# A change to a kernel

A Trainium2 kernel in raw Bass. Each change is traced through the code before it is run; then its result is given, and at the end why.

## The inputs

From the reference program:

~~~python
kernel_name = 'mk_gnn_preln_d4_gnn_r32_9c6296'
~~~

The reference program's inputs, by name, type and shape:

~~~text
x: float32 [3125, 128]
src: int32 [50000]
dst: int32 [50000]
edge_attr_16: float32 [50000, 16]
edge_attr_4: float32 [50000, 4]
edge_attr_8: float32 [50000, 8]
node_type_4: int32 [3125]
L1_gnn_W1: float32 [160, 128]
L1_gnn_b1: float32 [128]
L1_gnn_W2: float32 [128, 128]
L1_gnn_b2: float32 [128]
L2_gnn_W_l: float32 [128, 128]
L2_gnn_b_l: float32 [128]
L2_gnn_W_r: float32 [128, 128]
L2_gnn_b_r: float32 [128]
L2_gnn_att: float32 [4, 32]
L2_gnn_bias: float32 [128]
L3_gnn_W_up_s: float32 [32, 32]
L3_gnn_W_up_v: float32 [32, 32]
L3_gnn_W_r1: float32 [8, 8]
L3_gnn_W_r2: float32 [8, 128]
L3_gnn_W_dn_s: float32 [64, 64]
L3_gnn_W_dn_v: float32 [64, 32]
L3_gnn_W_sk_s: float32 [4, 32, 64]
L3_gnn_W_sk_v: float32 [4, 32, 32]
~~~

## The kernel

This version passes the check below. Parts that the changes do not touch are left out, as marked.

~~~python
from contextlib import ExitStack
import concourse.bass as bass
from concourse import mybir
F32 = mybir.dt.float32
BF16 = mybir.dt.bfloat16
I32 = mybir.dt.int32
F32R = mybir.dt.float32r
ALU = mybir.AluOpType
ACT = mybir.ActivationFunctionType
AX = mybir.AxisListType.X
P = 128
NODES, D = 3125, 128
EDGES = 50000
NBLK = -(-NODES // P)
NPAD = NBLK * P
NT = -(-EDGES // P)
NV = NT + NBLK - 1
VB = 5
NB = NV // VB
DEPTH = 3
SB = 4
NS = -(-NV // SB)
CHUNKS = 5
CB = NBLK // CHUNKS
PEEL = 5
LAST = ((NB - 1) % DEPTH, (NB - 1) // DEPTH)
VG = -(-NV // P)
VW = VG * P
HEADS, C = 4, 32
# ... lines 30 to 45 left out
SUBW = 16
SUBS = NPAD // SUBW
PER_BLK = P // SUBW
SPAN = 32
SLOTS = SUBS + -(-NT // SPAN) - 1
OVER = SLOTS - SUBS
# ... lines 52 to 63 stand in the diff
HW = D + 2
SA = 17
GRP = 7
NSRC = 448
# ... lines 68 to 70 left out
VPG = P // 8
RG = -(-NV // VPG)
ROWS_RING = 5
GROUPS = ((0, 0, 64), (0, 64, 128), (1, 0, 64), (1, 64, 128), (2, 0, 64), (2, 64, 96), (2, 96, 128), (3, 0, NV - 3 * P))
# ... lines 75 to 81 stand in the diff
    with ctx:
        def sb(name, shape, dt=F32):
            return ctx.enter_context(nc.sbuf_tensor(name, shape, dt))
        def sem(name):
# ... lines 86 to 104 left out
        HB = place("HB", [P, NBLK * HW])
        H = HB[:, 0:NBLK * D].rearrange("p (b d) -> p b d", b=NBLK)
# ... lines 107 to 112 left out
        AT = place("AT", [P, ROWS, NV + 1])
        EI = place("EI", [P, 5, VW])
# ... lines 115 to 118 left out
        OH = place("OH", [P, DEPTH, VB, P])
        dst_rows = place("dst_rows", [P, VG, 3, P])
        invalid_neg = place("invalid_neg", [P, VG, P])
        begins = place("begins", [P, 4 * NT + 600])
        low_sums = sb("low_sums", [P, 2, HW])
        sum_words = low_sums[0:1, 0, 0:NS].bitcast(I32)
        node_of_row = sb("node_of_row", [P, OBLK, NBLK])
        jumps = sb("jumps", [P, OVER])
        src_idx = sb("src_idx", [P, NV + 1], I32)
        gather_idx = sb("gather_idx", [P, DEPTH, VB], I32)
        block_words = sb("block_words", [1, NB], I32)
# ... lines 130 to 134 left out
        zeros_b = sb("zeros_b", [P, KEYS], BF16)
        stv = sb("stv", [P, 8, GA])
        stvi = sb("stvi", [P, GA], I32)
        bv = sb("bv", [P, GA])
        small = sb("small", [P, 8, NBLK])
# ... lines 140 to 144 left out
        means = sb("means", [P, NBLK, 32])
# ... lines 146 to 148 left out
        rowi = begins[0:1, 0:2 * NT + 600].bitcast(I32)
        rowf = begins[0:1, 2 * NT + 600:4 * NT + 600]
# ... lines 151 to 159 left out
        PS = ctx.enter_context(nc.psum_tensor("PS", [P, 8, 512], F32))
        PSF = PS[:, :, :].rearrange("p a b -> p (a b)")
        def view(t, offset, dims, parts=P, dt=None):
            t, at = t if isinstance(t, tuple) else (t, 0)
            width = 1
            for n in t.shape[1:]:
                width *= n
            return bass.AP(t, offset + at, [[width, parts]] + [list(d) for d in dims])
        def adj(slot):
            return lambda c, m: exact((RX, slot * ABLK + c * m), [[1, m]])
# ... lines 170 to 172 left out
        H0 = view(HB, 0, [[HW, NBLK], [1, HW]])
# ... lines 174 to 176 left out
        assert HIGH0_AT + NPAD <= 7680 and (NBLK - IN_AT) * D + OBLK * 2 * HW <= 4 * NT + 600
        def high(p, c):
            return (AT, PART1_AT + c * D) if p else (SCR, HIGH0_AT + c * D)
        def low(p, c):
            if p == 0:
                return HB, c * HW
            return (AT, PART1_AT + (NBLK + c) * D) if c < IN_AT else (begins, (c - IN_AT) * D)
        def over_sums(j):
            return begins, (NBLK - IN_AT) * D + j * 2 * HW
        def sel_tile(m):
            return EI, m % SEL_RING * P
        def exact(at, dims, parts=P):
            tensor, offset = at
            name = [n for n, u in (("HB", HB), ("RX", RX), ("SCR", SCR), ("AT", AT), ("EI", EI), ("G", G), ("begins", begins)) if u is tensor][0]
            return bass.AP(ALL_R, SIZES[name][0] + offset, [[ALL_W, parts]] + [list(d) for d in dims])
        def both(p, c, w):
            first, second = (high(p, c), low(p, c)) if p else (low(p, c), high(p, c))
            gap = exact(second, [[1, 1]]).offset - exact(first, [[1, 1]]).offset
# ... lines 195 to 197 left out
        scratch = zeros_b[:, 0:2 * D].bitcast(F32)
        KS = view(OH, 0, [[NVA + 1, 2], [1, NVA + 1]])
        WORD_AT = RING * ABLK
# ... lines 201 to 209 stand in the diff
        assert all((m * 171 >> 12) == m // (RING * PER_BLK) for m in range(SUBS))
        def wide(at, n):
            return exact((RX, 0), [[WIDE, NBLK], [1, 64 * SUBW]])[:, :, bass.ds(at, n)]
# ... lines 213 to 216 left out
            return view(G, g * 2 * P, [[1, 2 * P]])
        def key_hot(v):
            r = v % HOTS
# ... lines 220 to 227 stand in the diff
            nodes = list(range(NBLK)) if i % 2 else list(range(NBLK - 1, -1, -1))
            for b in list(range(NBLK, SBLK)) + nodes:
                n = len(STEPS)
# ... lines 231 to 238 left out
                slot = holds.index(b)
                used[slot] = n
                STEPS.append((i, b, slot, fetch, last))
        N_STEP = len(STEPS)
        ROWS_OF = [P if b < SBLK - 1 else SLOTS * SUBW - b * P for b in range(SBLK)]
        stored = lambda r: len(range(r, SBLK, RING))
        SPREAD = FULL - FIRST
        BATCH_OF = [list(range(NB * (n - FIRST) // SPREAD, NB * (n + 1 - FIRST) // SPREAD)) if FIRST <= n < FULL else [] for n in range(N_STEP)]
        assert sum(BATCH_OF, []) == list(range(NB))
# ... lines 248 to 258 left out
        assert 2 * NSRC + LA <= 1280
# ... lines 260 to 274 left out
        def fill_copy(f):
            g, j = FILLS[f]
            n = 1 if j == 1 else 4
            if j < 2:
                w = P
                dst = view(EI, 4 * j * VW + g * P, [[VW, n], [1, w]])
# ... lines 281 to 294 left out
        assert GROUPED_AT <= DEPTH * VB * (D + P) - 4 * VB * LA
# ... lines 296 to 330 left out
        SIZE = [min(SB, NV - SB * j) for j in range(NS)]
# ... lines 332 to 362 left out
        static = lambda i, at, n, step=1: view(HB, STATIC_AT + i * ROW_W + at, [[step, n]], 4)
# ... lines 364 to 374 left out
        assert HM_AT + 2 * SPECIES * 2 * P <= SH * (NV + 1)
        SKIP_STEP = 3
        assert SKIP_STEP * (NBLK + 1) < NB - DEPTH
        KEPT = 20
        def skip_sum(b):
            return view(AT, (SH + 4) * (NV + 1) + b * OUTW, [[1, OUTW]]) if b < KEPT else view(HB, (b - KEPT) * OUTW, [[1, OUTW]])
        assert KEPT * OUTW <= (ROWS - SH - 4) * (NV + 1)
        def bc(ap_tensor, offset, dims, parts=P):
            return view(ap_tensor, offset, dims, parts)
        S = {}
        def s(name):
            if name not in S:
                S[name] = sem(name)
            return S[name]
        block = ctx.enter_context(nc.Block())
        def batches(eng, body):
            for k in range(NB):
                body(k, k % DEPTH, k // DEPTH)
        uses = lambda p: (NB - 1 - p) // DEPTH + 1
# ... lines 394 to 399 left out
        def gate(eng):
            eng.sem_inc(s("gates_passed"))
# ... lines 402 to 412 left out
        def _(sp):
# ... lines 414 to 420 left out
            sp.dma_start(rowi[:, 2 * NT:2 * NT + VW], block_of_visit.rearrange("g v -> (g v)").rearrange("(o n) -> o n", o=1)).then_inc(s("blocks_in"), 16)
# ... lines 422 to 429 left out
                             view(RX, 20 * P + g * P // 2, [[1, P // 2]]).bitcast(mybir.dt.int16)).then_inc(s("near_stored"), 16)
            for g in range(2, VG):
                store_radial_rows(g)
# ... lines 433 to 439 stand in the diff
            for r in range(RING):
                sp.wait_ge(s(f"block_moved{r}"), 16 * stored(r))
            sp.wait_ge(s("vectors_moved"), 16)
            for n, (i, b, slot, fetch, last) in enumerate(STEPS):
# ... lines 444 to 446 left out
                if fetch:
                    sp.wait_ge(s("block_summed"), last + 1)
                    m = NBLK * ROWS_OF[b]
                    sp.dma_start(exact((RX, slot * ABLK), [[1, m]]).bitcast(F32), adjacency[b][:, 0:m]).then_inc(s(f"block_moved{slot}"), 16)
# ... lines 451 to 457 left out
            sp.wait_ge(s("attrs_summed"), NB)
            sp.dma_start(view(AT, SPECIES_AT + NPAD + SPECIES * OUTW, [[1, VW]], 1).bitcast(I32),
                         block_of_visit.rearrange("g v -> (g v)").rearrange("(o n) -> o n", o=1)).then_inc(s("blocks_in"), 16)
            for i in range(2):
# ... lines 462 to 466 left out
                if i == 0:
                    sp.wait_ge(s("attrs_summed"), NB)
# ... lines 469 to 474 left out
                    for k in range(NS + DEPTH):
# ... lines 476 to 480 left out
                        if k >= DEPTH:
                            n = k - DEPTH
                            slot, w = n % ROWS_RING, SIZE[n] * D
                            sp.wait_ge(s(f"score_gathered{slot}"), 16 * SB * (n // ROWS_RING) + 16 * SIZE[n])
                            sp.dma_start(gathered_rows[:, n * SB * D:n * SB * D + w], score_rows(slot).rearrange("p a b -> p (a b)")[:, 0:w]).then_inc(s(f"rows_stored{slot}"), 16)
# ... lines 486 to 496 left out
                if i == 1:
                    def load_hidden(k, p, m):
                        if late(k, DEPTH):
                            sp.wait_ge(s("conv_weights_made"), k - DEPTH + 1)
                        sp.dma_start(bc(SCR, CH_AT + p * P, [[1, P]], 8 * VB),
                                     radial_hidden[bass.ds(k * 8 * VB, 8 * VB), :]).then_inc(s(f"hidden_back{p}"), 16)
# ... lines 503 to 511 left out
        def _(pool):
# ... lines 513 to 515 left out
            pool.iota(stvi[:], pattern=[[P, GA]], base=0, channel_multiplier=1).then_inc(s("constants_made"), 1)
# ... lines 517 to 519 left out
            pool.memset(AT[:, 16:17, :], 1.0).then_inc(s("constants_made"), 1)
            pool.iota(iota_h[:, 0:NSRC], pattern=[[1, NSRC]], base=1, channel_multiplier=0).then_inc(s("constants_made"), 1)
            pool.iota(iota_h[:, NSRC:NSRC + P], pattern=[[1, P]], base=0, channel_multiplier=0).then_inc(s("constants_made"), 1)
            pool.memset(zeros_b[:], 0.0).then_inc(s("constants_made"), 1)
# ... lines 524 to 529 stand in the diff
                pool.indirect_dma_start(built_ids(g), None, edge_ids, at).then_inc(s("built_ids_in"), 16)
            pool.wait_ge(s("tiles_found"), 1)
            for g in range(VG):
                at = bass.IndirectOffsetOnAxis(ap=tvi[:, g:g + 1], axis=0)
                pool.indirect_dma_start(id_rows(g), None, edge_ids, at).then_inc(s("ids_in"), 16)
            for g in range(VG):
                at = bass.IndirectOffsetOnAxis(ap=tvi[:, g:g + 1], axis=0)
                if g >= 2:
# ... lines 538 to 543 stand in the diff
            for k in range(NS):
                i, m = k % ROWS_RING, k // ROWS_RING
                if k >= ROWS_RING:
                    pool.wait_ge(s("z_read"), k - ROWS_RING + 1)
                    pool.wait_ge(s(f"rows_stored{i}"), 16 * m)
                for q in range(SIZE[k]):
                    v = SB * k + q
                    pool.indirect_dma_start(score_rows(i)[:, q], None, tables[0],
                                            bass.IndirectOffsetOnAxis(ap=src_idx[:, v:v + 1], axis=0)).then_inc(s(f"score_gathered{i}"), 16)
            pool.wait_ge(s("species_loaded"), 32)
            pool.tensor_copy(view(AT, SPECIES_AT, [[1, NPAD]]), view(AT, SPECIES_AT, [[1, NPAD]]).bitcast(I32)).then_inc(s("species_ready"), 1)
            for i, name in ((1, "conv"),):
                pool.wait_ge(s("table_written"), written(i + 1))
                def gather(k, p, m):
# ... lines 558 to 562 left out
                    for q in range(VB):
                        pool.indirect_dma_start(G[:, p, q, :], None, tables[i],
                                                bass.IndirectOffsetOnAxis(ap=gather_idx[:, p, q:q + 1], axis=0)
# ... lines 566 to 568 left out
        def _(act):
            load_all(act)
            def deviation(n):
                act.wait_ge(s("var_ready"), n + 1)
                act.activation(small[:, 4, :], small[:, 3, :], ACT.Sqrt).then_inc(s("std_ready"), 1)
            def norm_part(n):
# ... lines 575 to 578 left out
                for b in range(4 * ACT_GROUPS):
                    ins = act.activation(to[:, b, :], X[:, b, :], ACT.Relu, bias=small[:, 2, b:b + 1], scale=small[:, 5, b:b + 1])
                    if b % 4 == 3:
                        ins.then_inc(s("normed_act"), 1)
            def copy_idx(name, k, p, m):
# ... lines 584 to 586 left out
                act.copy(gather_idx[:, p, :], src_idx[:, bass.ds(VB * k, VB)]).then_inc(s(f"{name}_idx_ready"), 1)
            def copy_fills(first, last):
                for f in range(first, last):
                    act.wait_ge(s("fill_turned"), f + 1)
                    dst, src = fill_copy(f)
                    act.copy(dst, src).then_inc(s("fill_copied_act"), 1)
            act.wait_ge(s("constants_made"), 11)
            copy_fills(0, KINDS_AT)
            for g in range(GA):
# ... lines 596 to 608 stand in the diff
                act.wait_ge(s("means_turned"), g + 1)
                act.copy(view(SCR, g * 512, [[1, w]], 32), PS[0:32, 4 + g % 2, 0:w]).then_inc(s("mt_ready"), 1)
            def copy_picked(g):
                act.wait_ge(s("mt_ready"), 7 + g)
                act.wait_ge(s("src_means_picked"), g + 2)
                act.copy(view(SCR, g * NSRC, [[1, NSRC]], 16), PS[0:16, 6 + g % 2, 0:NSRC]).then_inc(s("mt_ready"), 1)
            def dst_hot(k):
# ... lines 616 to 618 left out
                act.copy(attr_parts(p)[:, :, 0:16], view(AT, VB * k, [[1, VB], [NV + 1, 16]]))
                for q in range(VB):
                    ins = act.activation(OHD(p)[:, q], iota[:], ACT.Abs, bias=view(EI, 3 * VW + VB * k + q, [[1, 1]]), scale=-1.0)
                ins = act.activation(hot_src(p, VB - 1), iota_h[:, 0:NSRC], ACT.Abs, bias=view(EI, 2 * VW + VB * k + VB - 1, [[1, 1]]), scale=-1.0)
# ... lines 623 to 626 left out
            def copy_low(n):
# ... lines 628 to 632 left out
                act.copy(low_sums[0:ROWS_OF[b], n % 2, 0:w], PS[0:ROWS_OF[b], n % 2, 0:w]).then_inc(s("low_copied"), 1)
            def select_over(n):
                i, b = STEPS[n][0:2]
                u = n - OBLK * (i + 1)
                if u >= 2:
                    act.wait_ge(s("block_summed"), (u - 2) // NBLK * SBLK + OBLK + (u - 2) % NBLK + 1)
                for j in range(OBLK):
                    tile = view(sel_tile(OBLK * u + j), 0, [[1, P]])
                    act.activation(tile, iota[:], ACT.Abs, bias=node_of_row[:, j, b:b + 1], scale=-1.0).then_inc(s("sel_made"), 1)
                    act.wait_ge(s("sel_made"), 2 * (OBLK * u + j) + 1)
                    act.activation(exact(sel_tile(OBLK * u + j), [[1, P]]), tile, ACT.Relu, bias=1.0, scale=-1.0).then_inc(s("sel_made"), 1)
            act.wait_ge(s("near_stored"), 16 * VG)
            for j in range(SLOTS // 2):
                word = act.value_load(pair_words[0:1, j:j + 1], min_val=0, max_val=(RING * PER_BLK + OVER) << 16)
                act.wait_ge(s("visit_built"), (word & 1023) + 1)
                b = 2 * j // PER_BLK
                if 2 * j % PER_BLK == 0 and RING <= b < NBLK:
                    act.wait_ge(s(f"block_moved{b % RING}"), 16 * (b // RING))
                for q in range(2):
# ... lines 652 to 660 stand in the diff
                    if STEPS[n + 1][1] < NBLK:
                        select_over(n + 1)
                    if n + 1 == FIRST:
# ... lines 664 to 682 left out
            def sum_one_hot(j):
# ... lines 684 to 687 left out
                for q in range(n):
                    ins = act.activation(hot[:, q], iota[:], ACT.Abs, bias=view(EI, 3 * VW + v + q, [[1, 1]]), scale=-1.0)
# ... lines 690 to 695 left out
                act.copy(view(*padded(j), [[PAD, n], [HEADS, 2], [1, HEADS]]), view(HT, v * HEADS, [[HEADS, n], [MS_AT, 2], [1, HEADS]]))
# ... lines 697 to 731 left out
            def weights_and_hot(k, p):
                act.wait_ge(s("conv_weights_made"), k + 1)
                act.copy(bc(SCR, W_AT + p * VB * P, [[1, VB * P]]), bc(PS, 5 * 512, [[1, VB * P]])).then_inc(s("conv_weights"), 1)
# ... lines 735 to 764 left out
        def _(dve):
            steps = [0]
            def done(ins):
                steps[0] += 1
                ins.then_inc(s("dve_step"), 1)
                dve.wait_ge(s("dve_step"), steps[0])
# ... lines 771 to 778 left out
            def norm(n):
# ... lines 780 to 788 left out
                dve.tensor_scalar(small[:, 3, :], mean_var[:, :, 1], LN_EPS, None, ALU.add).then_inc(s("var_ready"), 1)
                dve.wait_ge(s("std_ready"), n + 1)
                done(dve.reciprocal(small[:, 5, :], small[:, 4, :]))
                dve.scalar_tensor_tensor(small[:, 2, :], mean_var[:, :, 0], -1.0, small[:, 5, :], ALU.mult, ALU.mult).then_inc(s("norm_scales"), 1)
# ... lines 793 to 820 left out
            cmp = view(HB, 0, [[NT, GA + 2], [1, NT]])
            crossed = view(HB, 2820, [[OVER, 2], [1, OVER]])
            begun = view(HB, 2860, [[OVER, 2], [1, OVER]])
            per_part = lambda i, n, w: view(stv, i * GA, [[1, n], [0, w]])
            done(dve.tensor_tensor(jumps[:], view(PS, 3 * 512 + SPAN - 1, [[SPAN, OVER]]), iota[:, 1:1 + OVER], ALU.add))
            dve.tensor_tensor(begun, view(jumps, 0, [[0, 2], [1, OVER]]), view(bv, 0, [[1, 2], [0, OVER]]), ALU.is_equal)
            done(dve.tensor_tensor(crossed, view(jumps, 0, [[0, 2], [1, OVER]]), view(bv, 0, [[1, 2], [0, OVER]]), ALU.is_le))
            dve.tensor_reduce(stv[:, 6, 0:2], begun, AX, ALU.add)
            done(dve.tensor_reduce(stv[:, 1, 0:2], crossed, AX, ALU.add))
            dve.tensor_tensor(cmp[:, 0:GA], view(PS, 2 * 512, [[0, GA], [1, NT]]), view(bv, 0, [[1, GA], [0, NT]]), ALU.is_lt)
            done(dve.tensor_tensor(stv[:, 2, 0:2], bv[:, 0:2], stv[:, 1, 0:2], ALU.subtract))
# ... lines 832 to 835 left out
            done(dve.scalar_tensor_tensor(turn, turn, -float(RING * PER_BLK), stv[:, 2, 0:2], ALU.mult, ALU.add))
            done(dve.tensor_tensor(stv[:, 3, 0:2], stv[:, 1, 0:2], turn, ALU.subtract))
            done(dve.tensor_scalar(stv[:, 3, 0:2], stv[:, 3, 0:2], float(RING * PER_BLK - 1), None, ALU.add))
            done(dve.tensor_tensor(stv[:, 6, 0:2], stv[:, 6, 0:2], stv[:, 3, 0:2], ALU.mult))
            done(dve.tensor_tensor(stv[:, 6, 0:2], stv[:, 6, 0:2], turn, ALU.add))
            done(dve.tensor_tensor(cmp[:, GA:GA + 2], view(PS, 3 * 512, [[0, 2], [1, NT]]), per_part(2, 2, NT), ALU.is_le))
            done(dve.tensor_scalar(stv[:, 1, 0:2], stv[:, 1, 0:2], float(SPAN), float(SPAN), ALU.mult, ALU.add))
            done(dve.tensor_tensor(stv[:, 1, 0:2], stv[:, 1, 0:2], stv[:, 2, 0:2], ALU.add))
            dve.tensor_reduce(view(stv, 0, [[1, GA]]), cmp[:, 0:GA], AX, ALU.add)
            done(dve.tensor_reduce(stv[:, 4, 0:2], cmp[:, GA:GA + 2], AX, ALU.add))
# ... lines 846 to 848 left out
            done(dve.tensor_tensor(stv[:, 3, :], bv[:], stv[:, 0, :], ALU.subtract))
            done(dve.tensor_scalar(stv[:, 3, :], stv[:, 3, :], float(SUBS - 1), None, ALU.min))
# ... lines 851 to 853 left out
            done(dve.tensor_scalar(stv[:, 4, :].bitcast(I32), stvi[:], SPAN.bit_length() - 1, None, ALU.arith_shift_right))
            done(dve.tensor_copy(stv[:, 4, :], stv[:, 4, :].bitcast(I32)))
            done(dve.tensor_tensor(stv[:, 4, :], stv[:, 4, :], stv[:, 3, :], ALU.add))
            dve.tensor_scalar(stv[:, 2, 0:2], stv[:, 2, 0:2], float(NVA), None, ALU.min).then_inc(s("merge_found"), 1)
# ... lines 858 to 863 left out
            done(dve.tensor_tensor(tv[:, 3, :], tv[:, 0, :], tv[:, 2, :], ALU.subtract))
            done(dve.tensor_scalar(tv[:, 4, :], tv[:, 3, :], float(NBLK - 1), None, ALU.min))
            dve.tensor_scalar(tv[:, 5, :], tv[:, 4, :], -float(P), None, ALU.mult).then_inc(s("blocks_ready"), 1)
# ... lines 867 to 883 stand in the diff
            key_word = lambda i: view(HB, i * GA * P, [[P, GA], [1, P]])
            dve.tensor_scalar(key_word(0).bitcast(I32), ids_of(0), 3, SUBW * 32 - SUBW, ALU.logical_shift_right, ALU.bitwise_and)
            dve.tensor_scalar(key_word(1).bitcast(I32), ids_of(1), SUBW - 1, None, ALU.bitwise_and)
            done(dve.tensor_scalar(key_word(2).bitcast(I32), ids_of(1), 4, None, ALU.logical_shift_right))
            done(dve.tensor_tensor(key_word(0).bitcast(I32), key_word(0).bitcast(I32), key_word(1).bitcast(I32), ALU.bitwise_or))
            dve.tensor_scalar(key_word(1).bitcast(I32), ids_of(0), P - 1, None, ALU.bitwise_and)
# ... lines 890 to 892 left out
            for g in range(GA):
                dve.scalar_tensor_tensor(key_rows(g)[:, 0:P], view(HB, (2 * GA + g) * P, [[1, P]]), stv[:, 3, g:g + 1], view(HB, g * P, [[1, P]]),
                                         ALU.is_equal, ALU.mult).then_inc(s("keys_ready"), 1)
            dve.wait_ge(s("keys_ready"), GA)
            dve.wait_ge(s("blocks_in"), 16)
            B0 = 2 * NT
            done(dve.tensor_copy(block_words[:], view(begins, B0, [[VB, NB]], 1).bitcast(I32)))
            for q in range(1, VB):
                done(dve.tensor_scalar(rowi[:, 0:NB], view(begins, B0 + q, [[VB, NB]], 1).bitcast(I32), 5 * q, None, ALU.logical_shift_left))
                done(dve.tensor_tensor(block_words[:], block_words[:], rowi[:, 0:NB], ALU.bitwise_or))
# ... lines 903 to 906 left out
            kind_word = lambda i: view(HB, i * VG * P, [[P, VG], [1, P]])
# ... lines 908 to 923 left out
            dve.tensor_scalar(invalid_neg[:], vb, 1.0, BIG, ALU.subtract, ALU.mult)
# ... lines 925 to 930 left out
            dve.tensor_copy(src_idx[:], EI[:, 0, 0:NV + 1]).then_inc(s("idx_made"), 1)
            dve.wait_ge(s("constants_made"), 8)
            def one_hot(dst, kind, k):
                return dve.tensor_tensor(dst, view(iota, 0, [[0, VB], [1, P]]), view(EI, kind * VW + VB * k, [[1, VB], [0, P]]), ALU.is_equal)
            dve.wait_ge(s("constants_made"), 10)
            dve.wait_ge(s("keys_copied"), GA)
            for i in range(2):
                dve.wait_ge(s(f"radial_rows_stored{i}"), 32)
            for v in range(NVA):
                if v >= HOTS:
                    dve.wait_ge(s("visit_built"), v - HOTS + 1)
                dve.tensor_scalar(src_hot(v), iota_h[:, NSRC:NSRC + P], KS[:, 1, v:v + 1], None, ALU.is_equal)
                dve.tensor_scalar(key_hot(v), iota_h[:, 0:KEYS], KS[:, 0, v:v + 1], None, ALU.is_equal).then_inc(s("visit_hot"), 1)
            dve.wait_ge(s("normed_act"), ACT_GROUPS)
            sixteenth, rest, over_rows = stv[:, 7, 0:2], stv[:, 5, 1:2], stv[:, 6, 0:2]
            over_sub = view(SCR, HIGH0_AT, [[1, OVER]])
            in_slot = view(SCR, HIGH0_AT + 16, [[OVER, 2], [1, OVER]])
            done(dve.tensor_tensor(over_sub, jumps[:], iota[:, 1:1 + OVER], ALU.subtract))
            done(dve.tensor_scalar(rest, stv[:, 5, 0:1], -float(SUBW), bv[:, 0:1], ALU.mult, ALU.add))
            done(dve.tensor_scalar(sixteenth, iota[:, 0:2], float(PER_BLK), stv[:, 5, 0:1], ALU.mult, ALU.add))
            done(dve.tensor_tensor(in_slot, view(iota, 0, [[0, 2], [1, OVER]]), per_part(7, 2, OVER), ALU.is_equal))
            done(dve.tensor_tensor(in_slot, in_slot, view(SCR, HIGH0_AT, [[0, 2], [1, OVER]]), ALU.mult))
            done(dve.tensor_reduce(over_rows, in_slot, AX, ALU.add))
            done(dve.tensor_scalar(over_rows, over_rows, float(SUBW), rest, ALU.mult, ALU.add))
            for j in range(OBLK):
                done(dve.tensor_scalar(node_of_row[:, j], iota[:, 0:NBLK], -float(P), over_rows[:, j:j + 1], ALU.mult, ALU.add))
            high0, low0 = exact((SCR, HIGH0_AT), [[D, NBLK], [1, D]]), exact((HB, 0), [[HW, NBLK], [1, D]])
            dve.memset(exact((SCR, HIGH0_AT + NBLK * D), [[1, 2]]).bitcast(F32), 0.0)
            dve.memset(exact((HB, D), [[HW, NBLK], [1, HW - D]]).bitcast(F32), 1.0)
            for j in range(OBLK):
                dve.memset(exact(over_sums(j), [[1, 2 * HW]]).bitcast(F32), 0.0)
            dve.tensor_copy(high0, H0[:, :, 0:D])
# ... lines 963 to 969 stand in the diff
            def attr_batch(k):
                p = k % 2
                if k >= 2:
# ... lines 973 to 980 left out
                def src_hot_of(q):
                    return dve.tensor_scalar(hot_src(p, q), iota_h[:, 0:NSRC], view(EI, 2 * VW + VB * k + q, [[1, 1]]), None, ALU.is_equal)
                dve.tensor_tensor(view(G, GROUP_AT, [[GRP, VB], [1, GRP]]), view(iota, 0, [[0, VB], [1, GRP]]),
                                  view(EI, VW + VB * k, [[1, VB], [0, GRP]]), ALU.is_equal)
                split = mark(dve.tensor_scalar(half(HIGH_AT).bitcast(I32), attrs(SA).bitcast(I32), 12, 12, ALU.logical_shift_right,
                                               ALU.logical_shift_left))
                src_hot_of(0)
                dve.wait_ge(s("dve_step"), split)
                split = mark(dve.tensor_tensor(half(LOW_AT), attrs(SA), half(HIGH_AT), ALU.subtract))
                dve.tensor_tensor(into(0), member, by_group(HIGH_AT), ALU.mult)
                dve.wait_ge(s("dst_hot"), 2 * k + 1)
                left_made = mark(dve.tensor_tensor(left, attrs(16), part16(0), ALU.subtract))
# ... lines 993 to 997 left out
                left_made = mark(dve.tensor_tensor(left, left, part16(1), ALU.subtract))
# ... lines 999 to 1002 left out
            def split_sums(n):
# ... lines 1004 to 1014 left out
                dve.tensor_tensor(exact((tensor, at + w), [[1, D]], m), scratch[0:m], exact((tensor, at), [[1, D]], m).bitcast(F32),
                                  ALU.subtract).then_inc(s("over_split"), 1)
                dve.wait_ge(s("over_split"), OBLK * i + b - NBLK + 1)
            def update_node(n):
                i, b = STEPS[n][0:2]
                w = HW if i == 0 else D
                u = n - OBLK * (i + 1)
# ... lines 1022 to 1025 left out
                if i == 0:
                    done(dve.tensor_scalar(small[:, 1, b:b + 1], lower[:, D:D + 1], 1.0, None, ALU.max))
                    dve.tensor_scalar(no_edges[:, b:b + 1], lower[:, D:D + 1], 0.5, None, ALU.is_lt)
                    done(dve.reciprocal(degree, small[:, 1, b:b + 1]))
# ... lines 1030 to 1036 left out
                if i < LAYERS - 1:
                    added = mark(added)
                    dve.wait_ge(s("dve_step"), split)
                    dve.tensor_tensor(exact(low(1 - p, b), [[1, D]]), scratch, part(high(1 - p, b)), ALU.subtract).then_inc(s("block_updated"), 1)
# ... lines 1041 to 1046 left out
            def attr_means():
                dve.wait_ge(s("attrs_summed"), NB)
# ... lines 1049 to 1057 left out
                dve.tensor_tensor(means[:, :, 16:32], means[:, :, 16:32], view(inv_deg, NBLK, [[1, NBLK], [0, 16]]), ALU.mult).then_inc(s("means_ready"), 1)
# ... lines 1059 to 1098 left out
            for g in range(7):
# ... lines 1100 to 1103 left out
                if (4 * g + w) // CB > 4 * g // CB:
                    dve.wait_ge(s("xl_copied"), g + 1)
                    dve.memset(small[:, 6, :], 0.0).then_inc(s("table_ready"), 1)
# ... lines 1107 to 1114 left out
            def hot_by_dst(k):
# ... lines 1116 to 1119 left out
                dve.tensor_scalar(view(OH, k % DEPTH * VB * P, [[1, w]]), near(k % DEPTH)[:, 0:w], tv[:, 0, 0:1], None, ALU.is_equal).then_inc(s("z_hot"), 1)
# ... lines 1121 to 1181 left out
            def pack_words():
# ... lines 1183 to 1185 left out
                shifted = view(AT, at + VW, [[1, NS]], 1).bitcast(I32)
# ... lines 1187 to 1191 left out
                dve.memset(small[:, 6, :], 0.0).then_inc(s("sum_words_made"), 1)
            def scan_visits(i):
                g, p0, p1 = GROUPS[i]
                n = p1 - p0
                masked = rows_of(HB, p0, n, 0, [[P, HEADS], [1, P]])
                flat = lambda t, at, step=1: rows_of(t, p0, n, at + (HEADS * P - 1 if step < 0 else 0), [[step, HEADS * P]])
# ... lines 1198 to 1204 left out
                dve.tensor_copy(rows_of(HT, p0, n, END_AT + 4, [[1, 4]]), rows_of(HB, p0, n, SUF_AT, [[P, 4]])).then_inc(s("to_turn"), 1)
# ... lines 1206 to 1225 left out
            def take_carries(i):
# ... lines 1227 to 1237 left out
                dve.memset(small[:, 6, :], 0.0).then_inc(s("to_turn"), 1)
# ... lines 1239 to 1248 left out
            def place_maxima(i):
                g, p0, p1 = GROUPS[i]
                n, v0 = p1 - p0, STARTS[i]
                if i:
# ... lines 1253 to 1255 left out
                    dve.tensor_tensor(dif, view(PS, Z_PS + 12, [[1, HEADS]]), dif, ALU.subtract).then_inc(s("turned_read"), 1)
                    dve.wait_ge(s("turned_read"), 5 * i + 5)
                    dve.tensor_scalar(arg, dif, view(AT, KEEP_AT + i, [[1, 1]]), None, ALU.mult).then_inc(s("maxima_placed"), 1)
                else:
                    dve.sem_inc(s("turned_read"))
                m = view(HT, MS_AT + v0 * HEADS, [[HEADS, n], [1, HEADS]])
                dve.tensor_tensor(m, m, view(EI, 4 * VW + v0, [[1, n], [0, HEADS]]), ALU.mult).then_inc(s("maxima_placed"), 1)
            def rescale(i):
# ... lines 1264 to 1274 left out
                dve.tensor_tensor(both[:, HEADS:8], both[:, HEADS:8], view(AT, ARG_AT, [[1, HEADS]]), ALU.subtract).then_inc(s("rescaled"), 1)
# ... lines 1276 to 1309 left out
            dve.tensor_tensor(old, old, node_max[:], ALU.subtract).then_inc(s("self_below_max"), 1)
# ... lines 1311 to 1334 left out
            for g in range(7):
# ... lines 1336 to 1339 left out
                if (4 * g + w // P) // CB > 4 * g // CB:
                    dve.wait_ge(s("up_copied"), g // 2 + 1)
                    dve.wait_ge(s("up_copied_act"), (g + 1) // 2)
                    dve.memset(small[:, 6, g:g + 1], 0.0).then_inc(s("table_ready"), 1)
# ... lines 1344 to 1408 left out
            dve.memset(small[:, 7, :], 0.0).then_inc(s("messages_summed"), 1)
            for b in range(NBLK):
                dve.wait_ge(s("update_made"), b + 1)
                dve.scalar_tensor_tensor(view(SCR, b * OUTW, [[1, OUTW]]), PS[:, 4 + b % 4, 0:OUTW], 0.5 * 32.0 ** -0.5, skip_sum(b), ALU.mult, ALU.add).then_inc(s("update_copied"), 1)
                if b + 1 in [b1 for b0, b1 in END_PARTS]:
                    dve.wait_ge(s("update_copied"), b + 1)
                    dve.memset(small[:, 7, :], 0.0).then_inc(s("update_ready"), 1)
# ... lines 1416 to 1427 left out
        def _(pe):
# ... lines 1429 to 1448 left out
            for g in range(GA):
# ... lines 1450 to 1458 left out
            def turn_fills(first, last):
                for f in range(first, last):
# ... lines 1461 to 1463 left out
                    if f == KINDS_AT:
                        pe.wait_ge(s("kinds_ready"), 1)
                        pe.wait_ge(s("keys_copied"), GA)
# ... lines 1467 to 1478 left out
            pe.wait_ge(s("words_made"), 1)
            for g in range(GA):
                pe.wait_ge(s("keys_ready"), g + 1)
                if g >= 4:
                    pe.wait_ge(s("keys_copied"), g - 3)
                for j in range(2):
# ... lines 1485 to 1498 stand in the diff
                word = pe.value_load(block_words[0:1, k:k + 1])
                pe.wait_ge(s("attrs_hot"), k + 1)
                pe.wait_ge(s("dst_hot"), 2 * k + 2)
                for q in range(VB):
                    for j in range(PARTS_L):
                        pe.matmul(PS[0:LA, 2, 0:NSRC], grouped(p, j)[:, q * LA:(q + 1) * LA], hot_src(p, q),
                                  start=False, stop=False, skip_group_check=True)
                for q in range(VB):
                    b = (word >> (5 * q)) & 31
                    ins = pe.matmul(PSF[:, bass.ds(b * DSLOT + 4 * 512, 48)], OHD(p)[:, q], attr_parts(p)[:, q],
                                    start=False, stop=False, skip_group_check=True)
                ins.then_inc(s("attrs_summed"), 1)
            def turn_means(g):
# ... lines 1512 to 1514 left out
                for b in range(w):
                    ins = pe.transpose(PS[0:32, 4 + g % 2, b * P:(b + 1) * P], means[:, 4 * g + b, :], ident[:])
                ins.then_inc(s("means_turned"), 1)
            def pick_means(g):
                if g == 0:
                    pe.wait_ge(s("means_ready"), 3)
                if g >= 2:
# ... lines 1522 to 1528 stand in the diff
                    pe.wait_ge(s(f"block_moved{slot}"), 16 * (stored(slot) + fetch))
                if n >= 2:
                    pe.wait_ge(s("sums_split"), n - 1)
# ... lines 1532 to 1535 left out
                for j, c in enumerate(order):
                    if i and n % SBLK == 0 and j in (0, NBLK - 2):
                        pe.wait_ge(s("block_updated"), NBLK * i - (2 if j == 0 else 0))
                    ins = pe.matmul(PS[0:m, n % 2, 0:2 * w], (adj(slot) if slot is not None else first_adj(b))(c, m), both(i % 2, c, w), start=j == 0, stop=j == NBLK - 1 and not node)
                if node:
                    u = n - OBLK * (i + 1)
                    pe.wait_ge(s("over_split"), OBLK * (i + 1))
                    pe.wait_ge(s("sel_made"), 2 * OBLK * (u + 1))
                    for j in range(OBLK):
                        ins = pe.matmul(PS[:, n % 2, 0:2 * w], exact(sel_tile(OBLK * u + j), [[1, P]]), exact(over_sums(j), [[1, 2 * w]]),
                                        start=False, stop=j == OBLK - 1)
# ... lines 1547 to 1594 left out
            def spread_ends():
                pe.wait_ge(s("ends_listed"), 2)
                for i in range(2):
                    for g in range(VG):
                        pe.transpose(PS[0:4, i, g * P:(g + 1) * P], view(HB, SIDE_AT + (i * VG + g) * 4, [[1, 4]]), ident[:])
# ... lines 1600 to 1797 left out
~~~

## The check

Each version is built for the chip and then run in the instruction-level simulator with its race detector on. The run must end, and the outputs must be finite and agree with the reference within bounds. A version can fail by a data race, a semaphore race, a deadlock, NaN or inf, wrong values, a read of memory that it has not written, or a refusal by the build. The simulator fills memory that was never written with NaN and refuses most reads of bytes that still belong to an earlier tile.

## Change 1, to the kernel above

~~~diff
--- before.py
+++ after.py
@@ -52,12 +52,12 @@
 SBLK = -(-SLOTS // PER_BLK)
 OBLK = SBLK - NBLK
 NVA = NT + SUBS - 1
-AV = 7
+AV = 6
 AB = -(-NVA // AV)
 GA = -(-(NVA + 1) // P)
 KEYS = NBLK * SUBW
 BANKS = 8
-ROOM_BIT = 3 * AV
+OPEN = BANKS // 2
 HOTS = 20
 RING = 3
 ABLK = NBLK * P
@@ -75,7 +75,7 @@
 DSLOT = 64
 assert CB * CHUNKS == NBLK
 assert GRP * NSRC >= NODES and all((s * 73 + 36) >> 11 == s * SUBW // NSRC for s in range(SUBS))
-assert NB * VB == NV and (NB - PEEL) % DEPTH == 0 and AV <= BANKS - 1 and AB * AV < GA * P and SLOTS % 2 == 0 and NVA == NT + SUBS - 1 and SPAN * P <= 4096 and SUBS % PER_BLK == 0 and OBLK == 2 and OVER < P
+assert NB * VB == NV and (NB - PEEL) % DEPTH == 0 and AV + 2 <= BANKS and AB * AV < GA * P and SLOTS % 2 == 0 and NVA == NT + SUBS - 1 and SPAN * P <= 4096 and SUBS % PER_BLK == 0 and OBLK == 2 and OVER < P
 def gnn_program(nc, x, edge_ids, last_dst, edge_attrs, species, w1a, w1b, b1, w2, row_params, wlr, wup,
                 wr1, wr2, wdn_a, wdn_b, wsk, out):
     ctx = ExitStack()
@@ -201,9 +201,19 @@
         sub_of_tile = HB[0:1, 0:NT]
         last_of_tile = HB[0:1, NT:2 * NT]
         pair_words = AT[0:1, 17, 0:SLOTS // 2].bitcast(I32)
-        BANK_W = AV + 1
-        bank_words = begins[0:1, 2 * NT + 602:2 * NT + 602 + AB * BANK_W].bitcast(I32)
-        assert 2 * NT + 602 + AB * BANK_W <= 4 * NT + 600 and (HOTS - 16) * KEYS // 2 <= 2 * NT + 602 and BANK_W % 4 == 0
+        BANK_W = 8
+        WORDS_AT = 2 * NT + VW + 2
+        SLOT_AT, STEP_AT = 0, 640
+        begin_words = begins[0:1, WORDS_AT:WORDS_AT + AB * BANK_W].bitcast(I32)
+        add_words = means[0:1].rearrange("p a b -> p (a b)")[:, 0:AB * BANK_W].bitcast(I32)
+        assert WORDS_AT + AB * BANK_W <= 4 * NT + 600 and (HOTS - 16) * KEYS // 2 <= WORDS_AT and AV < BANK_W
+        assert AB * BANK_W <= NBLK * 32 and SLOT_AT + AB * AV <= STEP_AT and 2 * (NVA + 1) + AB * AV <= DEPTH * VB * P
+        def by_visit(t, offset):
+            return view(t, offset, [[BANK_W, AB], [1, AV]], 1).bitcast(I32)
+        def flat(t, offset):
+            return view(t, offset, [[AV, AB], [1, AV]], 1).bitcast(I32)
+        begin_at, add_at = by_visit(begins, WORDS_AT), by_visit(means, 0)
+        opens, span = flat(EI, STEP_AT), flat(OH, 2 * (NVA + 1))
         WIDE = (RING * PER_BLK + OVER) * SUBW
         KEY_AT = 22 * (NV + 1)
         assert NBLK * WIDE <= SIZES["RX"][1] + NPAD + 1280 and ROWS * (NV + 1) - KEY_AT >= 16 * KEYS // 2
@@ -220,8 +230,6 @@
             return view(*((AT, KEY_AT + r * KEYS // 2) if r < 16 else (begins, (r - 16) * KEYS // 2)), [[1, KEYS // 2]]).bitcast(BF16)
         def src_hot(v):
             return view(G, v % HOTS * P // 2, [[1, P // 2]]).bitcast(BF16)
-        def banks(pair):
-            return view(PS, pair % (BANKS // 2) * 1024, [[512, 2], [1, KEYS]])
         STEPS = []
         holds, used = [None] * RING, [-1] * RING
         for i in range(LAYERS):
@@ -433,7 +441,7 @@
             sp.wait_ge(s("fill_copied_act"), N_FILL)
             sp.dma_start(vector_rows, view(AT, (SH + 1) * (NV + 1), [[1, 3 * (NV + 1)]])).then_inc(s("vectors_moved"), 16)
             for b in range(SBLK):
-                sp.wait_ge(s("pair_copied"), min(PER_BLK * (b + 1) + OVER, SLOTS) // 2)
+                sp.wait_ge(s("pair_copied"), OPEN + min(PER_BLK * (b + 1) + OVER, SLOTS) // 2)
                 at = b % RING * P if b < NBLK else (RING + b - NBLK) * P
                 m = ROWS_OF[b]
                 sp.dma_start(adjacency[b][:, 0:NBLK * m].rearrange("p (c n) -> p c n", c=NBLK), wide(at, m).bitcast(F32)).then_inc(s(f"block_moved{b % RING}"), 16)
@@ -524,6 +532,17 @@
             pool.wait_ge(s("constants_made"), 6)
             pool.affine_select(out=ident[:], in_=ident[:], compare_op=ALU.not_equal, fill=1.0, base=0,
                                pattern=[[-1, P]], channel_multiplier=1).then_inc(s("constants_made"), 1)
+            def place_banks():
+                pool.wait_ge(s("words_made"), 1)
+                at = lambda offset, n: view(EI, offset, [[1, n]], 1).bitcast(I32)
+                pool.memset(at(STEP_AT, 1), 1)
+                pool.tensor_tensor(at(STEP_AT + 1, AB * AV - 1), at(SLOT_AT + 1, AB * AV - 1), at(SLOT_AT, AB * AV - 1), ALU.subtract)
+                pool.tensor_tensor(span, begin_at, add_at, ALU.subtract).then_inc(s("banks_paired"), 1)
+                pool.wait_ge(s("banks_paired"), 1)
+                pool.tensor_tensor(span, span, opens, ALU.mult).then_inc(s("banks_paired"), 1)
+                pool.wait_ge(s("banks_paired"), 2)
+                pool.tensor_tensor(add_at, add_at, span, ALU.add)
+                pool.tensor_tensor(begin_at, begin_at, span, ALU.subtract).then_inc(s("banks_paired"), 1)
             pool.wait_ge(s("pairs_found"), 1)
             for g in range(GA):
                 at = bass.IndirectOffsetOnAxis(ap=stvi[:, g:g + 1], axis=0)
@@ -538,6 +557,8 @@
                     pool.wait_ge(s("fill_turned"), 5 * (g - 1))
                     pool.wait_ge(s(f"radial_rows_stored{g % 2}"), 16 * (g // 2))
                 pool.indirect_dma_start(view(SCR, (g % 2) * N_ATTR * P, [[1, N_ATTR * P]]), None, edge_attrs, at).then_inc(s(f"attrs_in{g % 2}"), 16)
+                if g == 1:
+                    place_banks()
             pool.memset(wr1_s[:], 0.0).then_inc(s("radial_zeroed"), 1)
             pool.wait_ge(s("idx_made"), 1)
             pool.wait_ge(s("table_written"), written(1))
@@ -596,13 +617,13 @@
                 w = min(P, NVA + 1 - g * P)
                 act.wait_ge(s("keys_turned"), g + 1)
                 act.copy(KS[:, :, g * P:g * P + w], PS[:, key_bank(g), 0:2 * P].rearrange("p (j v) -> p j v", j=2)[:, :, 0:w]).then_inc(s("keys_copied"), 1)
+            act.wait_ge(s("banks_paired"), 3)
             copy_fills(KINDS_AT, LAST_ATTRS)
             deviation(0)
             copy_fills(LAST_ATTRS, N_FILL)
             act.wait_ge(s("fill_copied_act"), N_FILL)
-            zeros2 = view(zeros_b, 0, [[0, 2], [1, KEYS]])
-            for j in range(BANKS // 2):
-                act.copy(banks(j), zeros2).then_inc(s("banks_zeroed"), 2)
+            for j in range(OPEN):
+                act.sem_inc(s("pair_copied"))
             norm_part(0)
             def copy_means(g):
                 w = min(4, NBLK - 4 * g) * P
@@ -652,9 +673,6 @@
                     to = wide(((word >> (10 + 6 * q)) & 63) << 4, SUBW)
                     ins = act.copy(to, view(PS, (2 * j + q) % BANKS * 512, [[SUBW, NBLK], [1, SUBW]]))
                 ins.then_inc(s("pair_copied"), 1)
-                if j < (SLOTS - BANKS) // 2:
-                    act.wait_ge(s("pair_copied"), j + 1)
-                    act.copy(banks(j), zeros2).then_inc(s("banks_zeroed"), 2)
             act.wait_ge(s("sage_ready"), 1)
             for n in range(N_STEP):
                 if n + 1 < N_STEP:
@@ -867,17 +885,17 @@
             dve.wait_ge(s("blocks_in_psum"), 1)
             dve.tensor_copy(vrow[:, 0:P], PS[0:4, 1, 0:P]).then_inc(s("blocks_turned"), 1)
             dve.wait_ge(s("merge_turned"), 1)
-            subs, some = HB[0:1, 1200:1200 + AB * AV].bitcast(I32), HB[0:1, 1800:1800 + AB].bitcast(I32)
+            subs = view(EI, SLOT_AT, [[1, AB * AV]], 1).bitcast(I32)
             dve.tensor_copy(subs[:, 0:4 * P], PS[0:1, 3, 0:4 * P])
             done(dve.tensor_copy(subs[:, 4 * P:AB * AV], PS[0:1, 1, 3 * P:3 * P + AB * AV - 4 * P]))
             places = HB[0:1, 2000:2000 + SLOTS // 2]
             done(dve.tensor_scalar(places, view(PS, 2 * 512, [[2, SLOTS // 2]], 1), 1024.0, -1.0, ALU.mult, ALU.add))
             done(dve.scalar_tensor_tensor(places, view(PS, 2 * 512 + 1, [[2, SLOTS // 2]], 1), 65536.0, places, ALU.mult, ALU.add))
             dve.tensor_tensor(pair_words, view(PS, 512 + P + 1, [[2, SLOTS // 2]], 1), places, ALU.add)
-            addresses = view(begins, 2 * NT + 602, [[BANK_W, AB], [1, AV]], 1).bitcast(I32)
-            done(dve.tensor_scalar(addresses, subs.rearrange("o (k q) -> o k q", q=AV), BANKS - 1, 9, ALU.bitwise_and, ALU.logical_shift_left))
-            done(dve.tensor_scalar(view(begins, 2 * NT + 602 + AV, [[BANK_W, AB]], 1).bitcast(I32), view(HB, 1200 + AV - 1, [[AV, AB]], 1).bitcast(I32), 1, None, ALU.add))
-            dve.memset(small[:, 7, :], 0.0).then_inc(s("words_made"), 1)
+            done(dve.tensor_scalar(add_at, flat(EI, SLOT_AT), BANKS - 1, 9, ALU.bitwise_and, ALU.logical_shift_left))
+            done(dve.tensor_scalar(begin_at, add_at, 512, None, ALU.add))
+            dve.tensor_scalar(begin_at, begin_at, (BANKS - 1) * 512, None, ALU.bitwise_and)
+            dve.tensor_scalar(view(begins, WORDS_AT + AV, [[BANK_W, AB]], 1).bitcast(I32), view(EI, SLOT_AT + AV - 1, [[AV, AB]], 1).bitcast(I32), 3, None, ALU.add).then_inc(s("words_made"), 1)
             dve.wait_ge(s("built_ids_in"), 16 * GA)
             ids_of = lambda i: view(RX, IDS_AT + i * P, [[3 * P, GA], [1, P]]).bitcast(I32)
             keys_of = lambda i: view(G, i * P, [[2 * P, GA], [1, P]])
@@ -963,7 +981,7 @@
             done(dve.tensor_tensor(X[:], X[:], H0[:, :, 0:D], ALU.add))
             done(dve.tensor_tensor(low0, H0[:, :, 0:D], high0.bitcast(F32), ALU.subtract))
             dve.memset(small[:, 7, :], 0.0).then_inc(s("sage_ready"), 1)
-            dve.wait_ge(s("pair_copied"), SLOTS // 2)
+            dve.wait_ge(s("pair_copied"), OPEN + SLOTS // 2)
             dve.memset(PS[:, 2, :], 0.0)
             dve.memset(PS[:, 4:8, :], 0.0).then_inc(s("sums_zeroed"), 1)
             dve.wait_ge(s("visit_built"), NVA)
@@ -1485,14 +1503,17 @@
                     ins = pe.transpose(PS[:, key_bank(g), j * P:(j + 1) * P], key_rows(g)[:, j * P:(j + 1) * P], ident[:])
                 ins.then_inc(s("keys_turned"), 1)
             turn_fills(KINDS_AT, N_FILL)
+            pe.wait_ge(s("banks_paired"), 3)
             for k in range(AB):
-                _, words = nc.values_load_multi_w_load_instructions(bank_words[0:1, k * BANK_W:(k + 1) * BANK_W], engines=[mybir.EngineType.PE], min_val=0, max_val=(BANKS - 1) * 512,
-                                                                    skip_runtime_bounds_check_because="a masked and shifted bank number, or the count of a slot")
-                pe.wait_ge(s("banks_zeroed"), words[AV] & 255)
+                begin_w, add_w = (nc.values_load_multi_w_load_instructions(words[0:1, k * BANK_W:(k + 1) * BANK_W], engines=[mybir.EngineType.PE], min_val=0, max_val=(BANKS - 1) * 512,
+                                                                           skip_runtime_bounds_check_because="a masked and shifted bank number, or the count of a slot")[1]
+                                  for words in (begin_words, add_words))
+                pe.wait_ge(s("pair_copied"), (begin_w[AV] >> 1) & 127)
                 for q in range(min(AV, NVA - AV * k)):
                     v = AV * k + q
                     pe.wait_ge(s("visit_hot"), v + 1)
-                    pe.matmul(PSF[:, bass.ds(words[q], KEYS)], src_hot(v), key_hot(v), start=False, stop=False,
+                    pe.matmul(PSF[:, bass.ds(begin_w[q], KEYS)], src_hot(v), key_hot(v), start=True, stop=False, skip_group_check=True)
+                    pe.matmul(PSF[:, bass.ds(add_w[q], KEYS)], src_hot(v), key_hot(v), start=False, stop=False,
                               skip_group_check=True).then_inc(s("visit_built"), 1)
             def attr_sums(k):
                 p = k % 2
@@ -1522,7 +1543,7 @@
                     pe.wait_ge(s("mt_ready"), 7 + g - 1)
                 pe.matmul(PS[0:16, 6 + g % 2, 0:NSRC], ident[0:LA, g * SA:g * SA + 16], view(SUMS, 0, [[1, NSRC]], LA),
                           start=True, stop=True).then_inc(s("src_means_picked"), 1)
-            pe.wait_ge(s("pair_copied"), SLOTS // 2)
+            pe.wait_ge(s("pair_copied"), OPEN + SLOTS // 2)
             pe.wait_ge(s("sage_ready"), 1)
             for n, (i, b, slot, fetch, last) in enumerate(STEPS):
                 if fetch:
~~~

### Trace

1. Hunks.
- Constants: `AV` 7→6, so `NVA`=391+200−1=590, `AB`=99, `AB*AV`=594, `GA`=5. `OPEN`=4.
- Assert: `AV + 2 <= BANKS` (8≤8); 594<640.
- Views: `begin_words` in `begins` at `WORDS_AT`, `add_words` in `means`, `opens` in `EI` at 640, `span` in `OH`.
- `banks()` removed.
- SP: `pair_copied` waits gain `OPEN`.
- Pool: new `place_banks`, semaphore `banks_paired`.
- Pool: `place_banks()` called after the g==1 attribute DMA.
- ACT: waits `banks_paired` 3; bank zeroing replaced by four `sem_inc(pair_copied)`.
- ACT: re-zeroing in the pair loop removed.
- DVE: `subs` moves to `EI`; `add_at`, `begin_at` and the count word are built; the closing memset is removed.
- DVE: `pair_copied` wait gains `OPEN`.
- PE: waits `banks_paired` 3; two word loads; a `start=True` and a `start=False` matmul per visit.
- PE: the later `pair_copied` wait gains `OPEN`.

2. Space. `NV`=415, `VG`=4, `VW`=512. `WORDS_AT`=782+512+2=1296; 1296+792=2088≤2164. `means` holds 800≥792. 594≤640. `span` starts at 2·591=1182, directly after `KS` (1182 words), and ends at 1776≤1920. `(HOTS-16)*KEYS//2`=800≤1296. The block words in `rowi` end at 782+512=1294, below 1296. All asserts hold.

3. Meaning of the words. `add_at`=(slot&7)·512, `begin_at`=next bank. `opens`=slot[v]−slot[v−1], with `opens[0]`=1. Where opens=1 the two swap: `add += span`, `begin -= span`. Visit 0, slot 0: begin writes bank 0, add writes junk into bank 1. A non-opening visit of slot 0: begin writes junk to bank 1, add accumulates in bank 0. The opening visit of slot 1 uses `start=True` on bank 1. The Trainium skill, "PSUM — Partial Sum Buffer", states that such a matmul clears the bank's bits and overwrites, so the junk over the 400 columns goes. The arithmetic holds if slots step by 0 or 1; the lines that form the slots are partly left out.

4. PSUM bank wait. The last slot of a batch is s, and its junk goes to bank (s+1)&7, which last held slot s−7, pair (s−7)//2. PE waits `(s+3)>>1`, which means (s+3)//2−4 pairs are copied. s=7: 5−4=1 pair, and slot 0 lies in pair 0. s=8: 1 pair, slot 1 lies in pair 0. s=211: 107−4=103 pairs, slot 204 lies in pair 102; 107≤127. Covered.

5. Deadlock in that loop? A batch of 6 starting at slot a ends at s≤a+5. For s=9 it needs pair 1 (slots 2,3), with a≥4, so those slots are complete in earlier batches. For s=7 it needs pair 0 with a≥2. ACT waits `visit_built` up to the pair's last visit, which lies in an earlier batch. No cycle shows. While ACT reads a finished pair, PE writes only banks of later slots, at most one ahead, and step 4 bounds those. First batch: s≤5 gives a wait of at most 4, and as low as 1. Four sequencer increments follow `fill_copied_act` N_FILL and each other, so any value 1 to 4 lies after the fills.

6. Are all 792 words written before the loads? `by_visit` writes columns 0–5 of each 8. `begins` also gets column 6. PE loads `words[0:1, k*8:(k+1)*8]`, all 8 columns. In the passing code `AV`=7 with the count in column 7 filled every word. Now column 7 of `begin_words` and columns 6, 7 of `add_words` get no write from the changed lines.
- `begins` is made with `place`. Columns 1296+8k+7 fall in 1303…2087. `rowi` spans 0…1382 and `rowf` 1382…2164. The printed writes to `rowi` reach 1294 only; writes to `rowf` are left out.
- `means` is its own `sb` tensor. Its printed write is in `attr_means`, after `attrs_summed` reaches `NB`. That comes from PE's `attr_sums`, which waits `attrs_hot`, made on DVE after `visit_built` reaches `NVA`. So it is later than the load. No printed earlier write covers `means[0, 6]` and `means[0, 7]`. At k=0 PE loads never-written words. Lines 146 to 148 and 151 to 159 are left out and could alias `means`. The values are unused, but the check counts the read, and the load is declared over them. This is a read of unwritten memory at k=0, if the run gets that far.

7. Earlier than that: DVE ordering at `words_made`. `done(...begin_at, add_at, 512...)` is waited. Then `dve.tensor_scalar(begin_at, begin_at, ..., bitwise_and)` has no increment, and the next instruction carries `words_made`. Pool waits on it and reads `begin_at`. The queue is FIFO, and the removed memset served the same role with both earlier writes under `done`. Now the masking write is ordered only through the following instruction's increment. The Trainium skill, "PSUM — Partial Sum Buffer", calls these queues strict FIFO and says attached increments fire on completion of the carrying instruction; it does not say that the earlier one has landed. Possible race. The `pair_words` write before it is covered by later `done` waits.

8. Pool neighbours. `memset(at(640,1))` and `tensor_tensor(at(641,593), ...)` write `opens` with no increment. The third instruction increments `banks_paired`, and Pool waits 1 before reading `opens`. Again order comes through a later instruction of the same engine; all run on partition 0, one Q7 core. In the last pair, `add_at += span` and `begin_at -= span` share only the read of `span`; the increment is on the second. No adjacent read-after-write exists. Integer subtract and multiply of values below 4096 are exact even in fp32; build legality of int32 multiply on Pool is not stated in the Trainium skill.

9. Reuse of `EI`. The fills with j<2 write `EI` at `4*j*VW + g*P`. ACT's wait on `banks_paired` 3 precedes `copy_fills(KINDS_AT, ...)`. `copy_fills(0, KINDS_AT)` runs before it; the content of `FILLS` is left out, but kinds fills are gated at `f == KINDS_AT`, which fits the wait. No deadlock: `place_banks` needs only `words_made`, at g==1, before the `fill_turned` waits of g≥2.

10. Reuse of `OH` and `means`. `span` is disjoint from `KS`, and later `OH` writes follow `visit_built`. Whether `OH`'s placement overlaps another early user is left out. `attr_means` overwrites `means` long after the loads. `key_hot` in `begins` stays below 800; `low(1, c)` and `over_sums` writes come later: the `over_sums` memsets follow `normed_act` only and start at `(NBLK-IN_AT)*D`, with `IN_AT` left out, a hazard of the same shape as with the old words at 784…1464, now shifted to 1296…2088. The assert allows these sums to end up to 2164, so an overlap is possible while PE still loads the last batches; DVE has by then passed `visit_built` 570 only, with batches 96–98 at words 2064…2088. Undecidable from the printed lines.

11. Removed waits: `banks_zeroed` is replaced by `pair_copied`; ACT's self-wait guarded only the removed zeroing. PE now holds 16 loaded words per batch against 8; a register limit is not stated.

12. Weighing. The races of steps 7, 8 and 10 are possible and depend on how completion order is counted or on unseen constants. The load of columns 6 and 7 of `add_words` from `means` happens on every schedule at k=0, and no printed line writes them first. The forecast is a read of never-written memory at the first word load.

Verdict before the run: it reads memory that it has not written, or goes out of bounds (chance of passing: 35 in 100).

### Result

The version read memory that it had not written, or went out of bounds.

~~~text
RuntimeError: Attempt to read data for sbuf tensor begins (id: 20) accessed memory that's partially uninitialized
~~~

## Trying a fix

Step 6 found this fault. The tensor `begins` in the message fits its unwritten column 7 of `begin_words`, word 1303 in PE's first load; columns 6 and 7 of `add_words` are the same slip in `means`. Zeroing these columns before `words_made` keeps both eight-word loads.

~~~diff
--- before.py
+++ after.py
@@ -893,4 +893,6 @@
             done(dve.scalar_tensor_tensor(places, view(PS, 2 * 512 + 1, [[2, SLOTS // 2]], 1), 65536.0, places, ALU.mult, ALU.add))
             dve.tensor_tensor(pair_words, view(PS, 512 + P + 1, [[2, SLOTS // 2]], 1), places, ALU.add)
+            dve.memset(view(begins, WORDS_AT + AV + 1, [[BANK_W, AB], [1, BANK_W - AV - 1]], 1), 0.0)
+            dve.memset(view(means, AV, [[BANK_W, AB], [1, BANK_W - AV]], 1), 0.0)
             done(dve.tensor_scalar(add_at, flat(EI, SLOT_AT), BANKS - 1, 9, ALU.bitwise_and, ALU.logical_shift_left))
             done(dve.tensor_scalar(begin_at, add_at, 512, None, ALU.add))
~~~

Every word of both loads is then written: 6 + 1 + 1 columns in `begins` and 6 + 2 in `means`. The memsets precede a `done` on DVE, and PE follows through `words_made` and `banks_paired`. Zero lies within the loads' bounds, and no space is added. The remaining risk is what the first fault hid: Pool's unmarked `add_at` write of step 8, or a left-out user of `rowf`. A pass is somewhat likelier than not. Chance of passing: 66 in 100.

The patched version passed the check.

The run confirms that no refused read is left and that nothing else fails this check; it was not run on a chip. It shows neither that the batch was k=0 nor that `means` needed its memset, since both rested on left-out lines. The over-read stays: PE never uses the zeros, so the patch only quiets the check. Shortening the slices at PE's loads would remove the unused reads.

## Why change 1 failed

The deciding rule is the check's: a register load of SBUF words that were never written fails, whether or not the value is used. Before the change `BANK_W = AV + 1` tied the load's width to the written columns. By the code only the checker objects: PE uses `begin_w[q]` and `add_w[q]` for q<6 and `begin_w[AV]`, and the runtime bounds check is skipped.

The trace in hindsight. Right line, wrong tensor: step 6 found the 8-word load over unwritten columns, but step 12 put its weight on "`add_words` from `means`". PE loads `begin_words` first, and the `means` claim rested on left-out lines.

Step 10 errs three times. "old words at 784…1464": 782+602=1384, plus 85·8, gives 1384…2064. "batches 96–98 at words 2064…2088" gives their words rightly but misses an open batch: `visit_built` 570 completes batch 94, leaving 95–98 at 2056…2088. "an overlap is possible" and "Undecidable" fall with it: `over_sums` ends at `(NBLK - IN_AT) * D` + 520, and since `IN_AT` counts whole blocks of 128 words, the assert's 2164 allows at most 12·128 + 520 = 2056, where the words of batch 95 start.

Step 9 and the `OH` question of step 10 rested on left-out lines. The unsignalled writes of steps 7 and 8 and the `over_sums` memsets of step 10 stand in the patched version, and the race detector accepts them. Pool's int32 multiply builds.

To carry over. When a change separates a row stride from the number of words written per row, compare the slice of each read, register loads included, with the columns written before it. Where several reads go past them, take them in the order the code issues them.
